# A change to a kernel

A Trainium2 kernel in raw Bass for eight cores. Each change is traced through the code before it is run; then its result is given, and at the end why.

## The inputs

From the reference program:

~~~python
kernel_name = 'mk_sandwich_d1_jaxref_1024_69ee8c'
def setup_inputs(seed: int = 0):
    np.random.seed(seed)
    _w = jnp.asarray
    def _L0_attn_setup():
        import jax, jax.numpy as jnp
        import numpy as np
        B, S, D = (1, 4096, 1024)
        H, W = (16, 512)
        HD = D // H
        key = jax.random.key(seed)
        k1, k2, k3 = jax.random.split(key, 3)
        x = jax.random.normal(k1, (B, S, D), dtype=jnp.float32)
        w_qkv = jax.random.normal(k2, (D, 3 * D), dtype=jnp.float32) * 0.02
        w_out = jax.random.normal(k3, (D, D), dtype=jnp.float32) * 0.02
        return {'x': x, 'w_qkv': w_qkv, 'w_out': w_out}
    _L0_attn_in = _L0_attn_setup()
    def _L0_ffn_setup():
        import jax, jax.numpy as jnp
        import numpy as np
        B, S, D = (1, 2048, 1024)
        I = 2048
        E = 8
        K = 2
        LIMIT = 7.0
        ALPHA = 1.702
        EPS = 1e-05
        def _swiglu(h):
            x_glu = jnp.minimum(h[..., ::2], LIMIT)
            x_lin = jnp.clip(h[..., 1::2], -LIMIT, LIMIT)
            return x_glu * jax.nn.sigmoid(ALPHA * x_glu) * (x_lin + 1.0)
        def _moe(t, gate_w, gate_b, mlp1_w, mlp1_b, mlp2_w, mlp2_b):
            T = t.shape[0]
            logits = t @ gate_w + gate_b
            top_v, top_i = jax.lax.top_k(logits, K)
            probs = jax.nn.softmax(top_v, axis=-1)
            w = jnp.zeros((T, E), t.dtype).at[jnp.arange(T)[:, None], top_i].set(probs)
            def body(acc, ew):
                w1, b1, w2, b2, we = ew
                h = _swiglu(t @ w1 + b1)
                y = h @ w2 + b2
                return (acc + we[:, None] * y, None)
            acc0 = jnp.zeros((T, t.shape[1]), t.dtype)
            acc, _ = jax.lax.scan(body, acc0, (mlp1_w, mlp1_b, mlp2_w, mlp2_b, w.T))
            return acc
        key = jax.random.key(seed)
        ks = jax.random.split(key, 4)
        s = 0.02
        return {'x': jax.random.normal(ks[0], (B, S, D), jnp.float32), 'norm_scale': jnp.ones((D,), jnp.float32), 'gate_w': jax.random.normal(ks[1], (D, E), jnp.float32) * s, 'gate_b': jnp.zeros((E,), jnp.float32), 'mlp1_w': jax.random.normal(ks[2], (E, D, 2 * I), jnp.float32) * s, 'mlp1_b': jnp.zeros((E, 2 * I), jnp.float32), 'mlp2_w': jax.random.normal(ks[3], (E, I, D), jnp.float32) * s, 'mlp2_b': jnp.zeros((E, D), jnp.float32)}
    _L0_ffn_in = _L0_ffn_setup()
    _d = {
        "L0_attn_x": _L0_attn_in["x"],
        "L0_attn_w_qkv": _L0_attn_in["w_qkv"],
        "L0_attn_w_out": _L0_attn_in["w_out"],
        "L0_ffn_norm_scale": _L0_ffn_in["norm_scale"],
        "L0_ffn_gate_w": _L0_ffn_in["gate_w"],
        "L0_ffn_gate_b": _L0_ffn_in["gate_b"],
        "L0_ffn_mlp1_w": _L0_ffn_in["mlp1_w"],
        "L0_ffn_mlp1_b": _L0_ffn_in["mlp1_b"],
        "L0_ffn_mlp2_w": _L0_ffn_in["mlp2_w"],
        "L0_ffn_mlp2_b": _L0_ffn_in["mlp2_b"],
    }
    _x0 = _d["L0_attn_x"]
    _d["L0_attn_x"] = jax.random.normal(jax.random.fold_in(jax.random.key(seed), 1), (8, 2048, 1024), dtype=_x0.dtype)
    del _x0
    return _d
~~~

## The kernel

This version passes the check below. Parts that the changes do not touch are left out, as marked.

~~~python
import numpy as np
# ... lines 2 to 7 stand in the diff
BF16 = mybir.dt.bfloat16
I32 = mybir.dt.int32
AF = mybir.ActivationFunctionType
AX = mybir.AxisListType
S, D, H, HD, W = 2048, 1024, 16, 64, 512
C = S // W
NT = S // 128
# ... lines 15 to 21 stand in the diff
assert NB == E + (2 * S - 1) // B
NU = NB * U
NTH = S // B
SKIP = 1 << 20
SB_END = 229344
EPS, ALPHA, LIMIT, NEG = 1e-5, 1.702, 7.0, -1.0e30
CSAT = float(ALPHA * LIMIT / (1.0 + np.exp(-ALPHA * LIMIT)))
# ... lines 29 to 102 left out
        for i, kind in enumerate(kinds):
# ... lines 104 to 121 left out
def build_nc():
    nc = bass.Bass("TRN2", target_bir_lowering=False, detect_race_conditions=False)
    x_d = nc.dram_tensor("x", [S, D], F32, kind="ExternalInput")
    wqkv_d = nc.dram_tensor("wqkv", [D, 3 * D], F32, kind="ExternalInput")
    wout_d = nc.dram_tensor("wout", [D, D], F32, kind="ExternalInput")
    ns_d = nc.dram_tensor("ns", [1, D], F32, kind="ExternalInput")
# ... lines 128 to 139 stand in the diff
    es = ExitStack()
    def sb(n, sh, dt):
        return es.enter_context(nc.sbuf_tensor(n, sh, dt))
    def sem(n):
        return es.enter_context(nc.semaphore(n))
    gwt = sb("gwt", [128, KC * E], F32)
    gbt = sb("gbt", [128, E], F32)
    idf = sb("idf", [128, 128], F32)
    idb = sb("idb", [128, 128], BF16)
    ust = sb("ust", [128, 128], BF16)
    onesb = sb("onesb", [128, 128], BF16)
    cdesc = sb("cdesc", [128, E], F32)
    cthr = sb("cthr", [128, NTH], F32)
# ... lines 153 to 158 stand in the diff
    mark = sb("mark", [128, 8], F32)
    par_in, xl_in, xr_in = sem("par_in"), [sem(f"xl{i}_in") for i in range(4)], [sem("xr0_in"), sem("xr1_in")]
    wv_in, wqk_in, wo_in = [sem("wv0_in"), sem("wv1_in")], [sem("wqk0_in"), sem("wqk1_in")], sem("wo_in")
    iota_ok, const_ok = sem("iota_ok"), sem("const_ok")
    x1_st, wbf_st = [sem("x10_st"), sem("x11_st")], [sem(f"wbf{i}_st") for i in range(E)]
    lnvar, lninv, t1_ok, t1T_mm, t1f_ok = sem("lnvar"), sem("lninv"), sem("t1_ok"), sem("t1T_mm"), sem("t1f_ok")
    v_mm, v_ok, qp_mm, qp_ok, kp_mm, kp_ok = sem("v_mm"), sem("v_ok"), sem("qp_mm"), sem("qp_ok"), sem("kp_mm"), sem("kp_ok")
    sc_mm, mx_ok, hl_ok, hlT_mm, hlc_ok = sem("sc_mm"), sem("mx_ok"), sem("hl_ok"), sem("hlT_mm"), sem("hlc_ok")
    shr_in = [sem("shr0_in"), sem("shr1_in")]
    k_mm, p_ok, av_mm, rc_ok, ao_ok = sem("k_mm"), sem("p_ok"), sem("av_mm"), sem("rc_ok"), sem("ao_ok")
    o_mm, oe_ok, ovar, oinv, x1_ok = sem("o_mm"), sem("oe_ok"), sem("ovar"), sem("oinv"), sem("x1_ok")
    esA = ExitStack()
    def sA(n, sh, dt):
        return esA.enter_context(nc.sbuf_tensor(n, sh, dt))
    def pA(n):
        return esA.enter_context(nc.psum_tensor(n, [128, 512], F32))
# ... lines 175 to 238 left out
    def pool_attn(e):
        e.iota(icol[:, :], [[0, 1]], channel_multiplier=1,
               allow_small_or_imprecise_dtypes=True).then_inc(iota_ok, 1)
        e.iota(irow[:, :], [[1, 128]], channel_multiplier=0,
               allow_small_or_imprecise_dtypes=True).then_inc(iota_ok, 1)
        e.iota(cdesc[:, :], [[-1, E]], base=E, channel_multiplier=0,
               allow_small_or_imprecise_dtypes=True).then_inc(iota_ok, 1)
        e.iota(cthr[:, :], [[B, NTH]], channel_multiplier=0,
               allow_small_or_imprecise_dtypes=True).then_inc(iota_ok, 1)
        e.iota(cle[:, :], [[1, E], [-1, E]], channel_multiplier=0,
               allow_small_or_imprecise_dtypes=True).then_inc(iota_ok, 1)
        e.iota(cblk[:, :], [[1, NB]], channel_multiplier=0,
               allow_small_or_imprecise_dtypes=True).then_inc(iota_ok, 1)
        e.iota(cpj[:, :], [[128, U]], channel_multiplier=1,
# ... lines 253 to 258 stand in the diff
        for h in range(2):
            e.dma_start(out=vdst[:, :, h * 512:(h + 1) * 512],
                        in_=wsrc[:, :, 2 * D + h * 512:2 * D + (h + 1) * 512]).then_inc(wv_in[h], 16)
            for m in (0, D):
                e.dma_start(out=wdst[:, :, m + h * 512:m + (h + 1) * 512],
                            in_=wsrc[:, :, m + h * 512:m + (h + 1) * 512]).then_inc(wqk_in[h], 16)
# ... lines 265 to 277 stand in the diff
        e.tensor_scalar(ust[:, :], irow[:, :], icol[:, :], None, OP.is_gt)
        e.memset(onesb[:, :], 1.0)
        e.memset(cthr[:, 0:1], -1.0)
        e.tensor_scalar(cle[:, :], cle[:, :], 0.0, None, OP.is_ge)
# ... lines 282 to 289 left out
        for what, *a in ORDER:
# ... lines 291 to 302 left out
            elif what == "lnapply":
# ... lines 304 to 308 left out
                e.tensor_scalar(t1tm[:, (j % 2) * D:(j % 2 + 1) * D], xln[:, j * D:(j + 1) * D],
                                lmv[:, 4 * j:4 * j + 1], lmv[:, 4 * j + 3:4 * j + 4],
                                OP.subtract, OP.mult).then_inc(t1_ok, 1)
# ... lines 312 to 325 left out
            elif what == "q":
# ... lines 327 to 329 left out
                e.tensor_reduce(mxv[:, 8 * (g % 2) + n:8 * (g % 2) + n + 1], psS[:, klo:512 + 128 * (n % 4 + 1)],
                                AX.X, OP.max).then_inc(mx_ok, 1)
            elif what == "shift":
# ... lines 333 to 339 left out
                e.scalar_tensor_tensor(hl[:, 8:16], m, -1.0, hl[:, 0:8], OP.mult, OP.subtract).then_inc(hl_ok, 1)
# ... lines 341 to 346 left out
            elif what == "ao":
# ... lines 348 to 353 left out
                e.tensor_tensor(aout[r, s0:s0 + W], psO[hh][r, :], rec[r, :], OP.mult).then_inc(ao_ok, 1)
# ... lines 355 to 374 left out
    def act_attn(e):
        for what, *a in ORDER:
            if what == "lnrstd":
# ... lines 378 to 381 left out
                e.activation(lmv[:, 4 * j + 3:4 * j + 4], lmv[:, 4 * j + 3:4 * j + 4], AF.Exp, scale=-0.5).then_inc(lninv, 1)
            elif what == "orstd":
# ... lines 384 to 387 left out
                e.activation(ost[:, 15:16], ost[:, 15:16], AF.Exp, scale=-0.5).then_inc(oinv, 1)
# ... lines 389 to 399 left out
            elif what == "vevict":
                c, half, j = a
                e.wait_ge(v_mm, 8 * c + 4 * half + j + 1)
                if c >= 2:
                    e.wait_ge(av_mm, KCUM[KC * (c - 1) + 4 * half + 4])
# ... lines 405 to 407 left out
                e.copy(dst[:, :, 128:192], src[:, :, 1, :]).then_inc(v_ok, 1)
            elif what == "oevict":
# ... lines 410 to 414 left out
                e.copy(tmpa[:, h * 512:(h + 1) * 512], out_bank(c, j, h)).then_inc(oe_ok, 1)
# ... lines 416 to 424 left out
            elif what == "rec":
# ... lines 426 to 433 left out
                e.activation(rec[r, :], rec[r, :], AF.Exp, scale=-1.0).then_inc(rc_ok, 1)
    def pe_attn(e):
        e.wait_ge(const_ok, 1)
        last = {}
        for what, *a in ORDER:
# ... lines 439 to 449 left out
            elif what in ("qp", "kp"):
                g, kc = a
# ... lines 452 to 459 left out
                mm = e.matmul(psP[0][:, :], wqk[:, m:m + 128], t1fm[c % 2][:, kc * W:(kc + 1) * W],
                              start=(kc == 0), stop=(kc == KC - 1))
                if kc == KC - 1:
                    mm.then_inc(qp_mm if what == "qp" else kp_mm, 1)
            elif what == "v":
                c, half, j, kc = a
                if kc == 0:
# ... lines 467 to 469 left out
                    e.wait_ge(wv_in[half], 16)
                    last[1] = (v_ok, 8 * c + 4 * half + j + 1)
                mm = e.matmul(psP[1][:, :], t1fm[c % 2][:, kc * W + j * 128:kc * W + (j + 1) * 128],
                              wvb[:, kc * D + half * 512:kc * D + (half + 1) * 512],
                              start=(kc == 0), stop=(kc == KC - 1))
                if kc == KC - 1:
                    mm.then_inc(v_mm, 1)
            elif what == "o":
# ... lines 478 to 488 left out
                mm = e.matmul(out_bank(c, j, h), aout[:, s0 + j * 128:s0 + (j + 1) * 128],
                              woutb[:, dk * D + h * 512:dk * D + (h + 1) * 512],
                              start=(dk == 0), stop=(dk == KC - 1))
                if dk == KC - 1:
                    mm.then_inc(o_mm, 1)
# ... lines 494 to 512 left out
            elif what == "shiftT":
# ... lines 514 to 516 left out
                e.transpose(psSb[0:16, 0:128], hl[:, :], idb[:, :]).then_inc(hlT_mm, 1)
            elif what == "k":
# ... lines 519 to 529 left out
                mm = e.matmul(psT[u % 2][:, qs:512], kaug[:, h0:h0 + 128], qaug[:, q0 + qs:q0 + W],
                              start=True, stop=(kq < 4))
                if kq >= 4:
                    mm = e.matmul(psT[u % 2][:, qs:qs + 128], idb[:, :], mkb[:, :], start=False, stop=True)
                mm.then_inc(k_mm, 1)
# ... lines 535 to 555 left out
        blk.tensor(pe_attn)
    esA.close()
    esB = ExitStack()
# ... lines 559 to 600 stand in the diff
        o += -(-(4 if dt != BF16 else 2) * w // 32) * 32
        return t
    o, scr, scr_end = scr, o, o
    sm = {}
# ... lines 605 to 625 stand in the diff
    psY = esB.enter_context(nc.psum_tensor("psY", [128, 1024], F32))
    ns_in, xst_ok, xri_ok, xv2_ok, xsi_ok = sem("ns_in"), sem("xst_ok"), sem("xri_ok"), sem("xv2_ok"), sem("xsi_ok")
    xs_ok, q_ok, t2_ok, xn_ok, qT_mm, qTa_ok, qTb_ok, g_mm = (sem("xs_ok"), sem("q_ok"), sem("t2_ok"), sem("xn_ok"), sem("qT_mm"),
                                                             sem("qTa_ok"), sem("qTb_ok"), sem("g_mm"))
    gd_ok, ge_ok, mb_ok, rank_mm, oh_ok, lst_mm, idx_ok = (sem("gd_ok"), sem("ge_ok"), sem("mb_ok"), sem("rank_mm"), sem("oh_ok"),
                                                          sem("lst_mm"), sem("idx_ok"))
# ... lines 632 to 644 stand in the diff
    def v8(t):
        return t[:, :].rearrange("p (t e) -> p t e", e=E)
    def turn_h(m):
        return m + 1 + min(-(-m // U), NB - 1)
    def turn_x(b):
        return 0 if b == 0 else turn_h(U * (b - 1)) + 1
    def sp_moe(e):
        for i in range(2):
            e.wait_ge(x1_st[i], 8 * NT)
        for cc in range(C):
            e.dma_start(out=xres[:, cc * 4 * D:(cc + 1) * 4 * D].rearrange("p (t d) -> p t d", d=D),
                        in_=x1_d[cc * W:(cc + 1) * W, :].rearrange("(t p) d -> p t d", p=128)).then_inc(x1r_in[cc], 16)
        e.dma_start(out=nsb[:, :], in_=ns_d[0:1, :].broadcast_to([128, D])).then_inc(ns_in, 16)
        for tt in range(NT):
            e.wait_ge(t2_ok, tt + 1)
            e.dma_start(out=t2_d[tt * 128:(tt + 1) * 128, :], in_=t2r[tt % 2][:, :]).then_inc(t2_st[tt % 2], 16)
# ... lines 661 to 697 stand in the diff
        for h in range(2):
# ... lines 699 to 753 stand in the diff
            if tt >= 2:
                e.wait_ge(qTa_ok, tt - 1)
                e.wait_ge(qTb_ok, tt - 1)
            for kc in range(KC):
                tr = e.transpose(psU[tt % 2][:, kc * 128:(kc + 1) * 128], qb[tt % 2][:, kc * 128:(kc + 1) * 128], idf[:, :])
# ... lines 759 to 764 left out
        for s in range(1, NT):
            e.matmul(psV[1][:, s * E:NT * E], onesb[:, :], mb[:, 0:(NT - s) * E], start=False, stop=(s == NT - 1))
        for tt in range(NT):
            mm = e.matmul(psY[:, 0:E], onesb[:, :], mb[:, tt * E:(tt + 1) * E], start=(tt == 0), stop=(tt == NT - 1))
        mm.then_inc(rank_mm, 1)
        e.wait_ge(oh_ok, 1)
        for i in range(2 * NT):
            mm = e.matmul(psY[:, 512:512 + 6 * NB], ohr[:, i * 128:(i + 1) * 128], rhs[:, i * 6 * NB:(i + 1) * 6 * NB],
# ... lines 773 to 781 stand in the diff
                pe_hT(e, n - 1)
            if n % U == 1 and n // U + 1 < NB:
                pe_xT(e, n // U + 1)
    def pe_gate(e, tt):
        e.wait_ge(qTa_ok, tt + 1)
        e.wait_ge(qTb_ok, tt + 1)
        for kc in range(KC):
            mm = e.matmul(psV[0][:, tt * E:(tt + 1) * E], qT[tt % 2][:, kc * 128:(kc + 1) * 128],
                          gwt[:, kc * E:(kc + 1) * E], start=(kc == 0), stop=(kc == KC - 1))
# ... lines 791 to 816 stand in the diff
        e.wait_ge(h_ok, m + 1)
        if k >= 2:
            e.wait_ge(tev_ok, k - 1)
        for c in range(4):
            tr = e.transpose(psV[k % 2][:, :].bitcast(BF16)[:, c * 128:(c + 1) * 128], ht[m % 2][:, c * 128:(c + 1) * 128], idb[:, :])
        tr.then_inc(hT_mm, 1)
# ... lines 823 to 835 stand in the diff
        e.wait_ge(xst_ok, 1)
        e.activation(sm["rr"][:, :], sm["va"][:, :], AF.Ln)
        e.drain()
        e.activation(xrr[:, :], sm["rr"][:, :], AF.Exp, scale=-0.5).then_inc(xri_ok, 1)
        e.wait_ge(xv2_ok, 1)
        e.activation(sm["vr"][:, :], sm["vr"][:, :], AF.Ln)
        e.drain()
        e.activation(sm["vr"][:, :], sm["vr"][:, :], AF.Exp, scale=-0.5).then_inc(xsi_ok, 1)
        e.wait_ge(xs_ok, 1)
        for tt in range(NT):
# ... lines 846 to 848 left out
            e.activation(t2r[tt % 2][:, :], qb[tt % 2][:, :], AF.Copy, scale=sm["ss"][:, tt:tt + 1]).then_inc(t2_ok, 1)
# ... lines 850 to 852 left out
            e.copy(qT[tt % 2][:, 512:1024], psU[tt % 2][:, 512:1024]).then_inc(qTb_ok, 1)
            if tt >= 2:
                e.wait_ge(xn_st[tt % 2], 16 * (tt // 2))
            e.activation(xnr[tt % 2][:, :], xres[:, tt * D:(tt + 1) * D], AF.Identity, scale=xrr[:, tt:tt + 1],
                         bias=xmr[:, tt:tt + 1]).then_inc(xn_ok, 1)
        e.wait_ge(gd_ok, 1)
        e.activation(sm["dd"][:, :], sm["dd"][:, :], AF.Exp).then_inc(ge_ok, 1)
        act_xfm(e, 0)
        for n in range(NU + 1):
            b, u = divmod(n, U)
            if n < NU:
                e.wait_ge(g_ok, n + 1)
                e.activation(gt[n % 2][:, :], gt[n % 2][:, :], AF.Silu, scale=ALPHA).then_inc(su_ok, 1)
# ... lines 866 to 874 stand in the diff
                act_weigh(e, b - 1)
        act_weigh(e, NB - 1)
        for tt in range(NT):
            e.wait_ge(zv_ok, tt + 1)
            e.activation(frr[:, tt:tt + 1], frr[:, tt:tt + 1], AF.Ln)
            e.drain()
            e.activation(frr[:, tt:tt + 1], frr[:, tt:tt + 1], AF.Exp, scale=-0.5).then_inc(zi_ok, 1)
            if tt >= 1:
                act_norm(e, tt - 1)
# ... lines 884 to 894 stand in the diff
    def dve_moe(e):
        s = {n: t[:, :] for n, t in sm.items()}
        for tt in range(NT):
            if tt % 4 == 0:
                e.wait_ge(x1r_in[tt // 4], 16)
            e.bn_stats(sm["st6"][:, 12 * tt:12 * tt + 6], xres[:, tt * D:tt * D + 512])
            e.bn_stats(sm["st6"][:, 12 * tt + 6:12 * tt + 12], xres[:, tt * D + 512:(tt + 1) * D])
        e.drain()
        for tt in range(NT):
# ... lines 904 to 915 left out
        e.tensor_tensor(s["ss"], s["vr"], xrr[:, :], OP.mult).then_inc(xs_ok, 1)
        e.wait_ge(ns_in, 16)
        for tt in range(NT + 1):
            if tt < NT:
# ... lines 920 to 922 left out
                e.scalar_tensor_tensor(qb[tt % 2][:, :], xres[:, tt * D:(tt + 1) * D], xmv[:, 2 * tt:2 * tt + 1],
                                       nsb[:, :], OP.subtract, OP.mult).then_inc(q_ok, 1)
            if tt >= 1:
# ... lines 926 to 928 left out
                e.tensor_copy(qT[(tt - 1) % 2][:, 0:512], psU[(tt - 1) % 2][:, 0:512]).then_inc(qTa_ok, 1)
# ... lines 930 to 950 left out
        e.tensor_tensor(s["dd"], s["mx2"], s["mx"], OP.subtract).then_inc(gd_ok, 1)
# ... lines 952 to 968 left out
        e.tensor_copy(whi[:, :], s["wgt"])
        e.drain()
        e.tensor_tensor(s["wrem"], s["wgt"], whi[:, :], OP.subtract)
        e.drain()
        e.tensor_copy(wmi[:, :], s["wrem"])
        e.drain()
        e.tensor_tensor(s["wrem"], s["wrem"], wmi[:, :], OP.subtract)
        e.drain()
        e.tensor_copy(wlo[:, :], s["wrem"])
# ... lines 978 to 983 left out
        e.tensor_reduce(s["nbk"], nk8[:, :].rearrange("p (e j) -> p e j", j=NTH), AX.X, OP.add)
        e.drain()
        e.tensor_tensor(v8(sm["nkm"]), v8(cle), s["nbk"].unsqueeze(1).broadcast_to([128, E, E]), OP.mult)
        e.drain()
        e.tensor_reduce(s["incl"], v8(sm["nkm"]), AX.X, OP.add)
        e.drain()
        e.tensor_tensor(s["bas"], s["incl"], s["nbk"], OP.subtract)
        e.tensor_scalar(s["tot"], s["incl"][:, E - 1:E], -1.0, None, OP.add)
        e.drain()
        e.scalar_tensor_tensor(v8(sm["pp"]), s["bas"].unsqueeze(1).broadcast_to([128, NT, E]), float(B),
                               v8(psV[1][:, 0:NT * E]), OP.mult, OP.add)
        e.drain()
        e.tensor_tensor(s["oh1"], s["oh1"], s["pp"], OP.mult)
        e.tensor_tensor(s["oh2"], s["oh2"], s["pp"], OP.mult)
        e.drain()
        e.tensor_reduce(s["pf"][:, 0:NT], oh1, AX.X, OP.add)
# ... lines 1000 to 1005 stand in the diff
        e.drain()
        e.tensor_copy(s["bf"], blki[:, :])
        e.tensor_copy(s["rf"], rowi[:, :])
        e.drain()
        NI = 2 * NT
        e.tensor_tensor(ohr[:, :].rearrange("p (i r) -> p i r", r=128), s["rf"].unsqueeze(2).broadcast_to([128, NI, 128]),
                        irow[:, :].unsqueeze(1).broadcast_to([128, NI, 128]), OP.is_equal)
# ... lines 1013 to 1022 left out
        e.tensor_scalar(s["bm"], cblk[:, :], s["tot"], None, OP.min)
        e.drain()
        e.tensor_tensor(v8(sm["bc8"]), b8(s["bm"], NB), s["incl"].unsqueeze(1).broadcast_to([128, NB, E]), OP.is_ge)
        e.drain()
        e.tensor_reduce(s["ebf"], v8(sm["bc8"]), AX.X, OP.add)
        e.memset(s["skp"][:, 0:1], 0.0)
        e.drain()
        e.tensor_tensor(s["skp"][:, 1:NB], s["ebf"][:, 1:NB], s["ebf"][:, 0:NB - 1], OP.is_equal)
# ... lines 1031 to 1048 stand in the diff
        l6 = s["lst"].rearrange("p (k b) -> p k b", b=NB)
        e.scalar_tensor_tensor(s["tokf"], l6[:, 1, :], 128.0, l6[:, 0, :], OP.mult, OP.add)
        e.tensor_scalar(s["emp"], l6[:, 2, :], -1.0, 1.0, OP.mult, OP.add)
        e.tensor_tensor(l6[:, 3, :], l6[:, 3, :], l6[:, 4, :], OP.add)
        e.drain()
        e.tensor_copy(gidx[:, :], s["tokf"])
        e.tensor_scalar(l6[:, 4, :], s["emp"], float(S), None, OP.mult)
        e.tensor_tensor(wsl[:, :], l6[:, 3, :], l6[:, 5, :], OP.add)
        e.drain()
        e.tensor_tensor(s["tokf"], s["tokf"], l6[:, 4, :], OP.add)
        e.drain()
        e.scalar_tensor_tensor(s["tokf"], s["emp"], icol[:, :], s["tokf"], OP.mult, OP.add)
# ... lines 1061 to 1072 stand in the diff
            e.wait_ge(su_ok, n + 1)
            if n >= 2:
                e.wait_ge(hT_mm, n - 1)
            e.drain()
            e.scalar_tensor_tensor(ht[n % 2][:, :], g[:, :], CSAT, l[:, :], OP.min, OP.mult).then_inc(h_ok, 1)
            if u == 1 and b >= 1:
# ... lines 1079 to 1086 stand in the diff
            e.bn_aggr(fmv[:, 2 * tt:2 * tt + 2], fst[:, 12 * tt:12 * tt + 12])
            e.drain()
            e.tensor_scalar(frr[:, tt:tt + 1], fmv[:, 2 * tt + 1:2 * tt + 2], EPS, None, OP.add).then_inc(zv_ok, 1)
# ... lines 1090 to 1092 left out
    def dve_mean(e, tt):
        e.wait_ge(zi_ok, tt + 1)
        e.scalar_tensor_tensor(fmr[:, tt:tt + 1], fmv[:, 2 * tt:2 * tt + 1], -1.0, frr[:, tt:tt + 1],
                               OP.mult, OP.mult).then_inc(zm_ok, 1)
# ... lines 1097 to 1106 stand in the diff
        blk.sync(sp_moe)
        blk.gpsimd(pool_moe)
        blk.vector(dve_moe)
# ... lines 1110 to 1115 left out
def _host_layout(L0_attn_x, L0_attn_w_qkv, L0_attn_w_out, L0_ffn_norm_scale,
# ... lines 1117 to 1121 left out
    w2 = np.asarray(L0_ffn_mlp2_w, np.float32)
    b1 = np.asarray(L0_ffn_mlp1_b, np.float32)
    def cols(a):
        return a.reshape(E, KC, 128, U, 512).transpose(0, 3, 2, 1, 4)
# ... lines 1126 to 1132 stand in the diff
        "ns": f(np.asarray(L0_ffn_norm_scale, np.float32).reshape(1, D)),
        "gatew": f(np.asarray(L0_ffn_gate_w, np.float32).reshape(KC, 128, E)
                   .transpose(1, 0, 2).reshape(128, KC * E)),
        "gateb": f(np.tile(np.asarray(L0_ffn_gate_b, np.float32)[None, :], (128, 1))),
        "wup": f(wup),
        "wdn": f(wdn),
# ... lines 1139 to 1150 left out
~~~

## The check

Each version is built for the chip and then run in the instruction-level simulator with its race detector on. The run must end, and the outputs must be finite and agree with the reference within bounds. A version can fail by a data race, a semaphore race, a deadlock, NaN or inf, wrong values, a read of memory that it has not written, or a refusal by the build. The simulator fills memory that was never written with NaN and refuses most reads of bytes that still belong to an earlier tile. The race detector takes semaphore waits and drains, with what follows from them, as order. Queue order serves between TensorE's matmuls and transposes, except in the row-tile case below; on another engine it does not order a compute instruction's write after an earlier compute instruction's read, whatever the distance. It also counts as data races, when nothing orders them, two engines on one PSUM bank and 32-partition quadrant, reads included; two matmuls from different row tiles of one tiling mode into one bank and quadrant; and two Pool instructions in which different Q7 cores both read or both write the same 16 partitions, the cores being counted from each operand's start partition. A wait on an engine's compute instruction covers its earlier compute instructions. Most reads of SBUF or PSUM bytes last written under another tensor's name are refused, padding included.

## Change 1, to the kernel above

~~~diff
--- before.py
+++ after.py
@@ -2,6 +2,7 @@
 import concourse.bass as bass
 import concourse.mybir as mybir
 from concourse.bass_utils import run_bass_kernel_spmd
+from concourse.bass import ds
 from concourse.alu_op_type import AluOpType as OP
 from contextlib import ExitStack
 F32 = mybir.dt.float32
@@ -15,7 +16,7 @@
 KC = D // 128
 E, IH = 8, 2048
 HC = IH // 128
-U = 4
+U, NP = 4, 2
 UW, DW = KC * 1024, 4 * D
 B = 128
 NB = 39
@@ -128,12 +129,12 @@
     gw_d = nc.dram_tensor("gatew", [128, KC * E], F32, kind="ExternalInput")
     gb_d = nc.dram_tensor("gateb", [128, E], F32, kind="ExternalInput")
     wup_d = nc.dram_tensor("wup", [E * U * 128, UW], F32, kind="ExternalInput")
-    wdn_d = nc.dram_tensor("wdn", [E * U * 128, DW], F32, kind="ExternalInput")
+    wdn_d = nc.dram_tensor("wdn", [E * NP * 128, 2 * DW], F32, kind="ExternalInput")
     b1_d = nc.dram_tensor("b1", [E * 2, 2 * 1024], F32, kind="ExternalInput")
     b2_d = nc.dram_tensor("b2", [E, D], F32, kind="ExternalInput")
     y_d = nc.dram_tensor("y", [S, D], F32, kind="ExternalOutput")
     wub_d = nc.dram_tensor("wub", [E * U * 128, UW], BF16)
-    wdb_d = nc.dram_tensor("wdb", [E * U * 128, DW], BF16)
+    wdb_d = nc.dram_tensor("wdb", [E * NP * 128, 2 * DW], BF16)
     t2_d = nc.dram_tensor("t2", [S, D], BF16)
     zt_d = nc.dram_tensor("zt", [S + B, D], F32)
     x1_d = nc.dram_tensor("x1", [S, D], F32)
@@ -153,6 +154,7 @@
     cle = sb("cle", [128, E * E], F32)
     cblk = sb("cblk", [128, NB], F32)
     cpj = sb("cpj", [128, U], F32)
+    cpow = sb("cpow", [128, 40], F32)
     ctt = sb("ctt", [128, 2 * NT], F32)
     irow = sb("irow", [128, 128], F32)
     icol = sb("icol", [128, 1], F32)
@@ -253,6 +255,9 @@
                allow_small_or_imprecise_dtypes=True).then_inc(iota_ok, 1)
         e.iota(ctt[:, :], [[0, 2], [1, NT]], channel_multiplier=0,
                allow_small_or_imprecise_dtypes=True).then_inc(iota_ok, 1)
+        for b in range(40):
+            op = e.memset(cpow[:, b:b + 1], float(1 << (b % 20)) if b < NB else 0.0)
+        op.then_inc(iota_ok, 1)
         wsrc = wqkv_d[:, :].rearrange("(k p) m -> p k m", p=128)
         wdst = wqk[:, :].rearrange("p (k m) -> p k m", k=KC)
         vdst = wvb[:, :].rearrange("p (k m) -> p k m", k=KC)
@@ -265,13 +270,13 @@
         e.dma_start(out=woutb[:, :].rearrange("p (k m) -> p k m", k=KC),
                     in_=wout_d[:, :].rearrange("(k p) m -> p k m", p=128)).then_inc(wo_in, 16)
         for i in range(E):
-            r0 = i * U * 128
-            e.dma_start(out=wub_d[r0:r0 + U * 128, :], in_=wup_d[r0:r0 + U * 128, :],
+            r0, r1 = i * NP * 128, i * U * 128
+            e.dma_start(out=wub_d[r1:r1 + U * 128, :], in_=wup_d[r1:r1 + U * 128, :],
                         max_dma_last_dim=8192).then_inc(wbf_st[i], 16)
-            e.dma_start(out=wdb_d[r0:r0 + U * 128, :], in_=wdn_d[r0:r0 + U * 128, :],
+            e.dma_start(out=wdb_d[r0:r0 + NP * 128, :], in_=wdn_d[r0:r0 + NP * 128, :],
                         max_dma_last_dim=8192).then_inc(wbf_st[i], 16)
     def dve_attn(e):
-        e.wait_ge(iota_ok, 8)
+        e.wait_ge(iota_ok, 9)
         e.tensor_scalar(mqb[:, :], irow[:, :], icol[:, :], NEG, OP.is_gt, OP.mult)
         e.tensor_scalar(mkb[:, :], irow[:, :], icol[:, :], NEG, OP.is_lt, OP.mult)
         e.tensor_scalar(idf[:, :], irow[:, :], icol[:, :], None, OP.is_equal)
@@ -559,42 +564,41 @@
     def at(n, sh, dt, off):
         return nc.alloc_sbuf_tensor_at(n, sh, dt, offset=off)
     base = nc.lookup_mloc(mark.name).addr + 32
-    wup = [at(f"wup{u}", [128, UW], BF16, base + u * 2 * UW) for u in range(U)]
-    o = base + U * 2 * UW
-    wdn = [at(f"wdn{u}", [128, DW], BF16, o + u * 2 * DW) for u in range(U)]
-    o += U * 2 * DW
-    NZ = 12
-    zin = [at(f"zin{i}", [128, D], F32, o + i * 4096) for i in range(NZ)]
-    o += 4 * UW + 4 * DW
+    wupd = at("wupd", [128, 2 * U * UW], BF16, base)
+    o = base + 4 * U * UW
+    wdn = [at(f"wdn{j}", [128, 2 * DW], BF16, o + j * 4 * DW) for j in range(NP)]
+    dn0 = o
+    o += NP * 4 * DW
     b1bc = at("b1bc", [128, U * 1024], F32, o)
     xnr = [at(f"xnr{i}", [128, D], F32, o + i * 4096) for i in range(2)]
     t2r = [at(f"t2r{i}", [128, D], BF16, o + 8192 + i * 2048) for i in range(2)]
     o += U * 4096
     b2bc = at("b2bc", [128, D], F32, o)
     o += 4096
-    xtm = [at(f"xtm{i}", [128, D], BF16, o + i * 2048) for i in range(3)]
-    o += 3 * 2048
+    xtm = [at(f"xtm{i}", [128, D], BF16, o + i * 2048) for i in range(2)]
+    o += 2 * 2048
     xfm = [at(f"xfm{i}", [128, KC * B], BF16, o + i * 2048) for i in range(2)]
     o += 2 * 2048
     scr = o
     gt = [at(f"gt{i}", [128, 512], F32, o + i * 2048) for i in range(2)]
     o += 2 * 2048
-    lt = [at(f"lt{i}", [128, 512], F32, o + i * 2048) for i in range(2)]
-    o += 2 * 2048
+    lt = at("lt", [128, 512], F32, o)
+    o += 2048
     ht = [at(f"ht{i}", [128, 512], BF16, o + i * 1024) for i in range(2)]
     o += 2 * 1024
-    hf = [at(f"hf{i}", [128, 4 * B], BF16, o + i * 1024) for i in range(3)]
-    o += 3 * 1024
-    ysb = [at(f"ysb{i}", [128, D], F32, o + i * 4096) for i in range(2)]
-    o += 2 * 4096
-    xres = at("xres", [128, NT * D], F32, base)
-    qb = [at(f"qb{i}", [128, D], F32, base + U * 2 * UW + i * 4096) for i in range(2)]
-    qT = [at(f"qT{i}", [128, D], F32, base + U * 2 * UW + 8192 + i * 4096) for i in range(2)]
-    nsb = at("nsb", [128, D], F32, base + U * 2 * UW + 16384)
-    ohr = at("ohr", [128, 2 * NT * 128], BF16, base + 4 * UW)
-    rhs = at("rhs", [128, 2 * NT * 6 * NB], BF16, base + 4 * UW + 8192)
-    assert 8192 + 2 * NT * 6 * NB * 2 <= 4 * UW
+    hf = [at(f"hf{i}", [128, 4 * B], BF16, o + i * 1024) for i in range(2)]
+    o += 2 * 1024
+    ysb = at("ysb", [128, D], F32, o)
+    o += 4096
+    half = base + 2 * U * UW
+    xres = at("xres", [128, NT * D], F32, half)
+    qb = [at(f"qb{i}", [128, D], F32, dn0 + i * 4096) for i in range(2)]
+    qT = [at(f"qT{i}", [128, D], F32, dn0 + 8192 + i * 4096) for i in range(2)]
+    nsb = at("nsb", [128, D], F32, dn0 + 16384)
+    ohr = at("ohr", [128, 2 * NT * 128], BF16, half)
+    rhs = at("rhs", [128, 2 * NT * 6 * NB], BF16, half + 8192)
     x1b = [at(f"x1b{i}", [128, D], F32, base + i * 4096) for i in range(NT)]
+    zin = [at(f"zin{i}", [128, D], F32, half + i * 4096) for i in range(NT)]
     def keep(n, w, dt):
         nonlocal o
         t = at(n, [128, w], dt, o)
@@ -605,21 +609,23 @@
     for n, w in (("st6", NT * 12), ("mv", NT * 2), ("va", NT), ("rr", NT), ("vr", NT), ("ss", NT),
                  ("lg", NT * E), ("oh1", NT * E), ("oh2", NT * E), ("ky", NT * E), ("ky2", NT * E), ("mx", NT), ("kx", NT),
                  ("mx2", NT), ("kx2", NT), ("dd", NT), ("pp", NT * E), ("pf", 2 * NT), ("bf", 2 * NT), ("rf", 2 * NT), ("ne", E),
-                 ("nkm", E * E), ("nbk", E), ("incl", E), ("bas", E), ("tot", 1), ("bm", NB), ("bc8", NB * E),
-                 ("ebf", NB), ("skp", NB), ("wr", NB), ("b2f", NB), ("wrem", 2 * NT), ("wgt", 2 * NT),
+                 ("nkm", E * E), ("nbk", E), ("incl", E), ("bas", E), ("tot", 1), ("bm", NB), ("bc8", NB * E), ("pq", NB * E),
+                 ("ebf", NB), ("skp", NB), ("wr", NB), ("nb", NB), ("kk", NB), ("par", 40), ("msk", 40), ("m2", 2), ("b2f", NB), ("wrem", 2 * NT), ("wgt", 2 * NT),
                  ("lst", 6 * NB), ("tokf", NB), ("emp", NB)):
         sm[n] = keep(n, w, F32)
     nk8 = keep("nk8", E * NTH, F32)
-    wif, b1f = keep("wif", NB * U, F32), keep("b1f", NB * 2, F32)
+    dnf, b1f = keep("dnf", NB * NP, F32), keep("b1f", NB * 2, F32)
+    ebi = keep("ebi", NB, I32)
     whi, wmi, wlo = keep("whi", 2 * NT, BF16), keep("wmi", 2 * NT, BF16), keep("wlo", 2 * NT, BF16)
     mb = keep("mb", NT * E, BF16)
     posi, blki, rowi = keep("posi", 2 * NT, I32), keep("blki", 2 * NT, I32), keep("rowi", 2 * NT, I32)
-    assert o <= scr_end
+    assert o <= scr_end, (o, scr_end)
+    o = scr
+    fst, fmv, frr, fmr = keep("fst", NT * 12, F32), keep("fmv", NT * 2, F32), keep("frr", NT, F32), keep("fmr", NT, F32)
     o = scr_end
-    widx, b1i, b2i = keep("widx", NB * U, I32), keep("b1i", NB * 2, I32), keep("b2i", NB, I32)
+    dni, upi, mski, b1i, b2i = keep("dni", NB * NP, I32), keep("upi", NB * 2 * U, I32), keep("mski", 2, I32), keep("b1i", NB * 2, I32), keep("b2i", NB, I32)
     gidx, sidx, wsl = keep("gidx", NB, I32), keep("sidx", NB, I32), keep("wsl", NB, F32)
     xmv, xrr, xmr = keep("xmv", 2 * NT, F32), keep("xrr", NT, F32), keep("xmr", NT, F32)
-    fst, fmv, frr, fmr = keep("fst", NT * 12, F32), keep("fmv", NT * 2, F32), keep("frr", NT, F32), keep("fmr", NT, F32)
     assert o <= SB_END
     psU = [esB.enter_context(nc.psum_tensor(f"psU{i}", [128, 1024], F32)) for i in range(2)]
     psV = [esB.enter_context(nc.psum_tensor(f"psV{i}", [128, 512], F32)) for i in range(2)]
@@ -632,13 +638,13 @@
     t2_st, xn_st = [sem("t20_st"), sem("t21_st")], [sem("xn0_st"), sem("xn1_st")]
     x1r_in = [sem(f"x1r{i}_in") for i in range(C)]
     b1_in, b2_in = [sem("b10_in"), sem("b11_in")], sem("b2_in")
-    up_in, dn_in = [sem(f"up{u}_in") for u in range(U)], [sem(f"dn{u}_in") for u in range(U)]
-    xtm_in = [sem(f"xtm{i}_in") for i in range(3)]
+    up_in, dn_in, nxt_ok = [sem(f"up{u}_in") for u in range(U)], [sem(f"dn{j}_in") for j in range(NP)], sem("nxt_ok")
+    xtm_in = [sem(f"xtm{i}_in") for i in range(2)]
     xT_mm, hT_mm, tev_ok = sem("xT_mm"), sem("hT_mm"), sem("tev_ok")
     up_mm, g_ok, l_ok, su_ok, h_ok, dn_mm, ye_ok, yw_ok = (sem("up_mm"), sem("g_ok"), sem("l_ok"), sem("su_ok"), sem("h_ok"),
                                                           sem("dn_mm"), sem("ye_ok"), sem("yw_ok"))
     zt_st = sem("zt_st")
-    x1_in, z_in = [sem(f"x1{i}_in") for i in range(C)], [sem(f"z{i}_in") for i in range(NZ)]
+    x1_in, z_in = [sem(f"x1{i}_in") for i in range(C)], [sem(f"z{i}_in") for i in range(NT)]
     zv_ok, zi_ok, zm_ok, zn_ok, out_ok, out_st = sem("zv_ok"), sem("zi_ok"), sem("zm_ok"), sem("zn_ok"), sem("out_ok"), sem("out_st")
     def b8(t, n=NT):
         return t.unsqueeze(2).broadcast_to([128, n, E])
@@ -661,37 +667,45 @@
             e.wait_ge(xn_ok, tt + 1)
             e.dma_start(out=zt_d[tt * 128:(tt + 1) * 128, :], in_=xnr[tt % 2][:, :]).then_inc(xn_st[tt % 2], 16)
         for tt in range(NT):
+            if tt == 0:
+                e.wait_ge(up_mm, (NB - 1) * U)
             if tt % 4 == 0:
-                e.wait_ge(up_mm, (NB - 1) * U + tt // 4 + 1)
+                e.wait_ge(up_in[tt // 4], 16 + 32 * (NB - 1))
             e.dma_start(out=x1b[tt][:, :], in_=x1_d[tt * 128:(tt + 1) * 128, :]).then_inc(x1_in[tt // 4], 16)
         e.wait_ge(zt_st, 16 * NB)
-        for tt in range(NZ):
+        for tt in range(NT):
             e.dma_start(out=zin[tt][:, :], in_=zt_d[tt * 128:(tt + 1) * 128, :]).then_inc(z_in[tt], 16)
         for tt in range(NT):
             e.wait_ge(out_ok, tt + 1)
             e.dma_start(out=y_d[tt * 128:(tt + 1) * 128, :], in_=x1b[tt][:, :]).then_inc(out_st, 16)
-            if tt + NZ < NT:
-                e.dma_start(out=zin[tt][:, :], in_=zt_d[(tt + NZ) * 128:(tt + NZ + 1) * 128, :]).then_inc(z_in[tt], 16)
         e.wait_ge(out_st, 16 * NT)
     def pool_moe(e):
-        w_most, b1_most, b2_most = e.to_reg(E * U * 128 - 1), e.to_reg(2 * E - 1), e.to_reg(E - 1)
+        up_most, dn_most, b1_most, b2_most = e.to_reg(E * U * 128 - 1), e.to_reg(E * NP * 128 - 1), e.to_reg(2 * E - 1), e.to_reg(E - 1)
         def fetch(dst, table, idx, most, done):
             e.indirect_dma_start(out=dst, out_offset=None, in_=table[:, :], in_offset=bass.IndirectOffsetOnAxis(ap=idx, axis=0),
                                  bounds_check=most, oob_is_err=False).then_inc(done, 16)
         def tokens(b):
-            e.indirect_dma_start(out=xtm[b % 3][:, :], out_offset=None, in_=t2_d[:, :],
-                                 in_offset=bass.IndirectOffsetOnAxis(ap=gidx[:, b:b + 1], axis=0)).then_inc(xtm_in[b % 3], 16)
+            e.indirect_dma_start(out=xtm[b % 2][:, :], out_offset=None, in_=t2_d[:, :],
+                                 in_offset=bass.IndirectOffsetOnAxis(ap=gidx[:, b:b + 1], axis=0)).then_inc(xtm_in[b % 2], 16)
         def add_rows(b):
             e.wait_ge(yw_ok, b + 1)
             if b >= 1:
                 e.wait_ge(zt_st, 16 * b)
             e.indirect_dma_start(out=zt_d[:, :], out_offset=bass.IndirectOffsetOnAxis(ap=sidx[:, b:b + 1], axis=0),
-                                 in_=ysb[b % 2][:, :], in_offset=None, compute_op=OP.add).then_inc(zt_st, 16)
+                                 in_=ysb[:, :], in_offset=None, compute_op=OP.add).then_inc(zt_st, 16)
+        def ahead(b, u):
+            e.wait_ge(up_mm, b * U + u + 1)
+            e.wait_ge(up_in[u], 16 + 32 * b)
+            for p in range(2):
+                v = (2 * b + p) * U + u
+                fetch(wupd[:, (p * U + u) * UW:(p * U + u + 1) * UW], wub_d, upi[:, v:v + 1], up_most, up_in[u])
         e.wait_ge(wbf_st[0], 32)
+        for u in range(U):
+            e.dma_start(out=wupd[:, u * UW:(u + 1) * UW], in_=wub_d[u * 128:(u + 1) * 128, :]).then_inc(up_in[u], 16)
         e.wait_ge(g_mm, NT)
+        for j in range(NP):
+            e.dma_start(out=wdn[j][:, :], in_=wdb_d[j * 128:(j + 1) * 128, :]).then_inc(dn_in[j], 16)
         e.wait_ge(xn_ok, NT)
-        for u in range(U):
-            e.dma_start(out=wdn[u][:, :], in_=wdb_d[u * 128:(u + 1) * 128, :]).then_inc(dn_in[u], 16)
         for i in range(2):
             e.wait_ge(t2_st[i], 8 * NT)
             e.wait_ge(xn_st[i], 8 * NT)
@@ -699,55 +713,40 @@
             e.dma_start(out=b1bc[:, h * 2048:(h + 1) * 2048],
                         in_=b1_d[h:h + 1, :].broadcast_to([128, 2048])).then_inc(b1_in[h], 16)
         e.dma_start(out=b2bc[:, :], in_=b2_d[0:1, :].broadcast_to([128, D])).then_inc(b2_in, 16)
-        for u in range(U):
-            if u == 2:
-                e.wait_ge(lst_mm, 1)
-            e.dma_start(out=wup[u][:, :], in_=wub_d[u * 128:(u + 1) * 128, :]).then_inc(up_in[u], 16)
         e.wait_ge(idx_ok, 1)
         tokens(0)
         tokens(1)
+        e.wait_ge(nxt_ok, 1)
         for b in range(NB):
             nb = b + 1
+            if 1 < nb < E:
+                e.wait_ge(wbf_st[nb], 32)
+            if b + 2 < NB:
+                e.wait_ge(xT_mm, b + 1)
+                tokens(b + 2)
             if nb < NB:
-                if nb < E:
-                    e.wait_ge(wbf_st[nb], 32)
-            if b >= 1:
-                e.wait_ge(dn_mm, (b - 1) * U + 3)
-                fetch(wdn[2][:, :], wdb_d, widx[:, b * U + 2:b * U + 3], w_most, dn_in[2])
-            if b + 2 < NB:
-                if b >= 1:
-                    e.wait_ge(xT_mm, b)
-                tokens(b + 2)
-            if b >= 1:
-                e.wait_ge(dn_mm, (b - 1) * U + 4)
-                fetch(wdn[3][:, :], wdb_d, widx[:, b * U + 3:b * U + 4], w_most, dn_in[3])
-            if nb < NB:
-                e.wait_ge(up_mm, b * U + 1)
-                fetch(wup[0][:, :], wub_d, widx[:, nb * U:nb * U + 1], w_most, up_in[0])
-                e.wait_ge(up_mm, b * U + 2)
-                fetch(wup[1][:, :], wub_d, widx[:, nb * U + 1:nb * U + 2], w_most, up_in[1])
+                ahead(b, 0)
+                ahead(b, 1)
                 e.wait_ge(l_ok, b * U + 2)
                 fetch(b1bc[:, 0:2048], b1_d, b1i[:, 2 * nb:2 * nb + 1], b1_most, b1_in[0])
             if b >= 1:
+                e.wait_ge(dn_mm, b * U)
+                fetch(wdn[1][:, :], wdb_d, dni[:, NP * b + 1:NP * b + 2], dn_most, dn_in[1])
                 add_rows(b - 1)
                 e.wait_ge(ye_ok, b)
                 fetch(b2bc[:, :], b2_d, b2i[:, b:b + 1], b2_most, b2_in)
             if nb < NB:
-                e.wait_ge(up_mm, b * U + 3)
-                fetch(wup[2][:, :], wub_d, widx[:, nb * U + 2:nb * U + 3], w_most, up_in[2])
-                e.wait_ge(dn_mm, b * U + 1)
-                fetch(wdn[0][:, :], wdb_d, widx[:, nb * U:nb * U + 1], w_most, dn_in[0])
-                e.wait_ge(up_mm, b * U + 4)
-                fetch(wup[3][:, :], wub_d, widx[:, nb * U + 3:nb * U + 4], w_most, up_in[3])
+                ahead(b, 2)
                 e.wait_ge(dn_mm, b * U + 2)
-                fetch(wdn[1][:, :], wdb_d, widx[:, nb * U + 1:nb * U + 2], w_most, dn_in[1])
+                fetch(wdn[0][:, :], wdb_d, dni[:, NP * nb:NP * nb + 1], dn_most, dn_in[0])
+                ahead(b, 3)
                 e.wait_ge(l_ok, b * U + 4)
                 fetch(b1bc[:, 2048:4096], b1_d, b1i[:, 2 * nb + 1:2 * nb + 2], b1_most, b1_in[1])
         add_rows(NB - 1)
         for tt in range(NT):
             e.wait_ge(x1_in[tt // 4], 64)
             e.wait_ge(zn_ok, tt + 1)
-            e.tensor_tensor(x1b[tt][:, :], x1b[tt][:, :], zin[tt % NZ][:, :], OP.add).then_inc(out_ok, 1)
+            e.tensor_tensor(x1b[tt][:, :], x1b[tt][:, :], zin[tt][:, :], OP.add).then_inc(out_ok, 1)
     def pe_moe(e):
         for tt in range(NT):
             e.wait_ge(q_ok, tt + 1)
@@ -773,9 +772,20 @@
                           start=(i == 0), stop=(i == 2 * NT - 1))
         mm.then_inc(lst_mm, 1)
         pe_xT(e, 0)
+        e.wait_ge(nxt_ok, 1)
+        masks = [nc.values_load(mski[0:1, i:i + 1], engines=[mybir.EngineType.PE], min_val=0, max_val=(1 << 20) - 1,
+                                skip_runtime_bounds_check_because="20 bits summed from zeros and ones") for i in range(2)]
         for n in range(NU + 2):
+            if n % U == 0 and n < NU:
+                b = n // U
+                bits = masks[b // 20] >> (b % 20) if b % 20 else masks[b // 20]
+                odd = bits & 1
+                side = odd * (U * UW)
             if n < NU:
-                pe_up(e, n)
+                pe_up(e, n, side)
+                if n % U == U - 1:
+                    for x in ([bits] if b % 20 else []) + [odd, side]:
+                        e.free_register(e.to_reg(x))
             if n >= 2:
                 pe_down(e, n - 2)
             if 1 <= n <= NU:
@@ -791,26 +801,30 @@
         mm.then_inc(g_mm, 1)
     def pe_xT(e, b):
         k = turn_x(b)
-        e.wait_ge(xtm_in[b % 3], 16 * (b // 3 + 1))
+        e.wait_ge(xtm_in[b % 2], 16 * (b // 2 + 1))
         if k >= 2:
             e.wait_ge(tev_ok, k - 1)
         else:
             e.wait_ge(idx_ok, 1)
         for kc in range(KC):
             tr = e.transpose(psV[k % 2][:, :].bitcast(BF16)[:, kc * 128:(kc + 1) * 128],
-                             xtm[b % 3][:, kc * 128:(kc + 1) * 128], idb[:, :])
+                             xtm[b % 2][:, kc * 128:(kc + 1) * 128], idb[:, :])
         tr.then_inc(xT_mm, 1)
-    def pe_up(e, n):
+    def pe_up(e, n, side):
         b, u = divmod(n, U)
         if u == 0:
             e.wait_ge(tev_ok, turn_x(b) + 1)
-        e.wait_ge(up_in[u], 16 * (b + 1))
+        e.wait_ge(up_in[u], 16 + 32 * b)
         if n >= 2:
             e.wait_ge(l_ok, n - 1)
         for g in range(2):
             for kc in range(KC):
+                shift = u * UW + kc * 1024 + g * 512
+                at_w = side + shift
                 mm = e.matmul(psU[n % 2][:, g * 512:(g + 1) * 512], xfm[b % 2][:, kc * B:(kc + 1) * B],
-                              wup[u][:, kc * 1024 + g * 512:kc * 1024 + (g + 1) * 512], start=(kc == 0), stop=(kc == KC - 1))
+                              wupd[:, ds(at_w, 512)], start=(kc == 0), stop=(kc == KC - 1))
+                for x in ([at_w] if shift else []) + [at_w * 2, at_w * 2 + base]:
+                    e.free_register(e.to_reg(x))
         mm.then_inc(up_mm, 1)
     def pe_hT(e, m):
         k = turn_h(m)
@@ -823,13 +837,13 @@
     def pe_down(e, m):
         b, u = divmod(m, U)
         e.wait_ge(tev_ok, turn_h(m) + 1)
-        e.wait_ge(dn_in[u], 16 * (b + 1))
+        e.wait_ge(dn_in[u // 2], 16 * (b + 1))
         if u == 0 and b >= 1:
             e.wait_ge(ye_ok, b)
         for c in range(4):
             for t in range(2):
-                mm = e.matmul(psY[:, t * 512:(t + 1) * 512], hf[m % 3][:, c * B:(c + 1) * B],
-                              wdn[u][:, c * D + t * 512:c * D + (t + 1) * 512],
+                mm = e.matmul(psY[:, t * 512:(t + 1) * 512], hf[m % 2][:, c * B:(c + 1) * B],
+                              wdn[u // 2][:, u % 2 * DW + c * D + t * 512:u % 2 * DW + c * D + (t + 1) * 512],
                               start=(u == 0 and c == 0), stop=(u == U - 1 and c == 3))
         mm.then_inc(dn_mm, 1)
     def act_moe(e):
@@ -866,9 +880,9 @@
             if n >= 1:
                 m = n - 1
                 e.wait_ge(hT_mm, m + 1)
-                if m >= 3:
-                    e.wait_ge(dn_mm, m - 2)
-                e.copy(hf[m % 3][:, :], psV[turn_h(m) % 2][:, :].bitcast(BF16)[:, 0:512]).then_inc(tev_ok, 1)
+                if m >= 2:
+                    e.wait_ge(dn_mm, m - 1)
+                e.copy(hf[m % 2][:, :], psV[turn_h(m) % 2][:, :].bitcast(BF16)[:, 0:512]).then_inc(tev_ok, 1)
             if u == 1 and b + 1 < NB:
                 act_xfm(e, b + 1)
             if u == 2 and 1 <= b:
@@ -884,11 +898,11 @@
         act_norm(e, NT - 1)
     def act_norm(e, tt):
         e.wait_ge(zm_ok, tt + 1)
-        e.activation(zin[tt % NZ][:, :], zin[tt % NZ][:, :], AF.Identity, scale=frr[:, tt:tt + 1],
+        e.activation(zin[tt][:, :], zin[tt][:, :], AF.Identity, scale=frr[:, tt:tt + 1],
                      bias=fmr[:, tt:tt + 1]).then_inc(zn_ok, 1)
     def act_weigh(e, b):
         e.wait_ge(ye_ok, b + 1)
-        e.activation(ysb[b % 2][:, :], ysb[b % 2][:, :], AF.Copy, scale=wsl[:, b:b + 1]).then_inc(yw_ok, 1)
+        e.activation(ysb[:, :], ysb[:, :], AF.Copy, scale=wsl[:, b:b + 1]).then_inc(yw_ok, 1)
     def act_xfm(e, b):
         e.wait_ge(xT_mm, b + 1)
         e.copy(xfm[b % 2][:, :], psV[turn_x(b) % 2][:, :].bitcast(BF16)).then_inc(tev_ok, 1)
@@ -1000,6 +1014,7 @@
         e.tensor_reduce(s["pf"][:, NT:2 * NT], oh2, AX.X, OP.add)
         e.drain()
         e.tensor_copy(posi[:, :], s["pf"])
+        e.wait_ge(xn_ok, NT)
         e.drain()
         e.tensor_scalar(blki[:, :], posi[:, :], 7, None, OP.arith_shift_right)
         e.tensor_scalar(rowi[:, :], posi[:, :], 127, None, OP.bitwise_and)
@@ -1031,18 +1046,18 @@
         e.drain()
         e.tensor_scalar(s["skp"], s["skp"], float(SKIP), None, OP.mult)
         e.drain()
-        e.scalar_tensor_tensor(s["wr"], s["ebf"], float(U * 128), s["skp"], OP.mult, OP.add)
+        e.scalar_tensor_tensor(s["wr"], s["ebf"], float(NP * 128), s["skp"], OP.mult, OP.add)
         e.tensor_tensor(s["b2f"], s["ebf"], s["skp"], OP.add)
         bh = b1f[:, :].rearrange("p (b h) -> p b h", h=2)
         e.scalar_tensor_tensor(bh[:, :, 0], s["ebf"], 2.0, s["skp"], OP.mult, OP.add)
         e.drain()
         e.tensor_scalar(bh[:, :, 1], bh[:, :, 0], 1.0, None, OP.add)
-        e.tensor_tensor(wif[:, :].rearrange("p (b u) -> p b u", u=U), s["wr"].unsqueeze(2).broadcast_to([128, NB, U]),
-                        cpj[:, :].unsqueeze(1).broadcast_to([128, NB, U]), OP.add)
+        e.tensor_tensor(dnf[:, :].rearrange("p (b j) -> p b j", j=NP), s["wr"].unsqueeze(2).broadcast_to([128, NB, NP]),
+                        cpj[:, 0:NP].unsqueeze(1).broadcast_to([128, NB, NP]), OP.add)
         e.tensor_copy(b2i[:, :], s["b2f"])
         e.drain()
         e.tensor_copy(b1i[:, :], b1f[:, :])
-        e.tensor_copy(widx[:, :], wif[:, :])
+        e.tensor_copy(dni[:, :], dnf[:, :])
         e.wait_ge(lst_mm, 1)
         e.tensor_copy(s["lst"], psY[:, 512:512 + 6 * NB])
         e.drain()
@@ -1061,12 +1076,56 @@
         e.drain()
         e.tensor_copy(sidx[:, :], s["tokf"])
         e.drain().then_inc(idx_ok, 1)
+        eq = v8(sm["bc8"])
+        per_e = irow[:, 0:E].unsqueeze(1).broadcast_to([128, NB, E])
+        e.tensor_tensor(eq, b8(s["ebf"], NB), per_e, OP.is_equal)
+        e.tensor_copy(ebi[:, :], s["ebf"])
+        e.memset(s["par"][:, NB:40], 0.0)
+        e.drain()
+        e.tensor_scalar(ebi[:, :], ebi[:, :], 1, None, OP.bitwise_and)
+        e.tensor_tensor(v8(sm["pq"]), eq, s["nbk"].unsqueeze(1).broadcast_to([128, NB, E]), OP.mult)
+        e.tensor_tensor(eq, eq, s["bas"].unsqueeze(1).broadcast_to([128, NB, E]), OP.mult)
+        e.drain()
+        e.tensor_copy(s["par"][:, 0:NB], ebi[:, :])
+        e.tensor_reduce(s["nb"], v8(sm["pq"]), AX.X, OP.add)
+        e.tensor_reduce(s["kk"], eq, AX.X, OP.add)
+        e.drain()
+        e.tensor_tensor(s["msk"], s["par"], cpow[:, :], OP.mult)
+        e.tensor_tensor(s["kk"], cblk[:, :], s["kk"], OP.subtract)
+        e.drain()
+        e.tensor_reduce(s["m2"], s["msk"].rearrange("p (i b) -> p i b", b=20), AX.X, OP.add)
+        e.tensor_scalar(s["kk"], s["kk"], -4.0, None, OP.mult)
+        e.drain()
+        e.tensor_copy(mski[:, :], s["m2"])
+        s["cv"], s["cw"], upf = s["bc8"][:, 0:NB * U], s["bc8"][:, NB * U:2 * NB * U], s["pq"]
+        cv, cw = [s[n].rearrange("p (b u) -> p b u", u=U) for n in ("cv", "cw")]
+        for u in range(U):
+            e.scalar_tensor_tensor(cv[:, :, u], s["nb"], float(u), s["kk"], OP.mult, OP.add)
+        e.drain()
+        e.tensor_scalar(s["cw"], s["cv"], 4.0, None, OP.is_ge)
+        e.drain()
+        e.scalar_tensor_tensor(s["cv"], s["cv"], 0.0, s["cw"], OP.is_ge, OP.subtract)
+        e.tensor_scalar(s["kk"], s["ebf"], float(U * 128), float(U * 128 + SKIP), OP.mult, OP.add)
+        e.tensor_scalar(s["msk"][:, 0:NB], s["par"][:, 0:NB], -1.0, 1.0, OP.mult, OP.add)
+        e.drain()
+        up4 = upf.rearrange("p (b q u) -> p b q u", q=2, u=U)
+        for p, w in ((0, "par"), (1, "msk")):
+            e.tensor_tensor(up4[:, :, p, :], cv, s[w][:, 0:NB].unsqueeze(2).broadcast_to([128, NB, U]), OP.mult)
+        e.tensor_tensor(cw, s["kk"].unsqueeze(2).broadcast_to([128, NB, U]),
+                        cpj[:, :].unsqueeze(1).broadcast_to([128, NB, U]), OP.add)
+        e.drain()
+        for p in range(2):
+            e.scalar_tensor_tensor(up4[:, :, p, :], up4[:, :, p, :], -float(SKIP), cw, OP.mult, OP.add)
+        e.drain()
+        e.tensor_copy(upi[:, :], upf)
+        e.drain().then_inc(nxt_ok, 1)
         for n in range(NU):
             b, u = divmod(n, U)
-            ps, g, l = psU[n % 2], gt[n % 2], lt[n % 2]
+            ps, g, l = psU[n % 2], gt[n % 2], lt
             e.wait_ge(up_mm, n + 1)
             e.wait_ge(b1_in[u // 2], 16 * (b + 1))
             e.tensor_tensor(g[:, :], ps[:, 0:512], b1bc[:, u * 1024:u * 1024 + 512], OP.add).then_inc(g_ok, 1)
+            e.drain()
             e.scalar_tensor_tensor(l[:, :], ps[:, 512:1024], 1.0, b1bc[:, u * 1024 + 512:(u + 1) * 1024], OP.add, OP.add).then_inc(l_ok, 1)
             e.drain()
             e.tensor_scalar(l[:, :], l[:, :], 1.0 - LIMIT, 1.0 + LIMIT, OP.max, OP.min)
@@ -1079,8 +1138,8 @@
                 dve_y(e, b - 1)
         dve_y(e, NB - 1)
         for tt in range(NT):
-            z = zin[tt % NZ]
-            e.wait_ge(z_in[tt % NZ], 16 * (tt // NZ + 1))
+            z = zin[tt]
+            e.wait_ge(z_in[tt], 16)
             e.bn_stats(fst[:, 12 * tt:12 * tt + 6], z[:, 0:512])
             e.bn_stats(fst[:, 12 * tt + 6:12 * tt + 12], z[:, 512:1024])
             e.drain()
@@ -1097,10 +1156,10 @@
     def dve_y(e, b):
         e.wait_ge(dn_mm, (b + 1) * U)
         e.wait_ge(b2_in, 16 * (b + 1))
-        if b >= 2:
-            e.wait_ge(zt_st, 16 * (b - 1))
+        if b >= 1:
+            e.wait_ge(zt_st, 16 * b)
         for t in range(2):
-            op = e.scalar_tensor_tensor(ysb[b % 2][:, t * 512:(t + 1) * 512], psY[:, t * 512:(t + 1) * 512],
+            op = e.scalar_tensor_tensor(ysb[:, t * 512:(t + 1) * 512], psY[:, t * 512:(t + 1) * 512],
                                         1.0 / ALPHA, b2bc[:, t * 512:(t + 1) * 512], OP.mult, OP.add)
         op.then_inc(ye_ok, 1)
     with nc.Block(no_gpsimd_drain=True) as blk:
@@ -1126,7 +1185,7 @@
     def bias(a):
         return a.reshape(E, U, 512)
     wup = np.stack([cols(w1[:, :, 0::2]), cols(w1[:, :, 1::2])], axis=4).reshape(E * U * 128, UW)
-    wdn = w2.reshape(E, U, 4, 128, D).transpose(0, 1, 3, 2, 4).reshape(E * U * 128, DW)
+    wdn = w2.reshape(E, U, 4, 128, D).transpose(0, 1, 3, 2, 4).reshape(E, NP, 2, 128, DW).transpose(0, 1, 3, 2, 4).reshape(E * NP * 128, 2 * DW)
     shared = {
         "wqkv": f(np.asarray(L0_attn_w_qkv, np.float32)),
         "wout": f(np.asarray(L0_attn_w_out, np.float32)),
~~~

### Trace

1. Hunks in order.
 - Imports: `ds`. Constants: `NP = 2`.
 - DRAM: `wdn`/`wdb` become [2048, 8192].
 - `cpow` is added, written by Pool memsets; `iota_ok` goes from 8 to 9.
 - Conversion DMAs: row ranges `r0`, `r1`.
 - SBUF map: `wupd` with two sides, paired `wdn`, two `xtm`, one `lt`, two `hf`, one `ysb`. `xres`/`ohr`/`rhs`/`zin` move to `half`, and `fst` moves to `scr`.
 - Index tensors: `dni`, `upi`, `mski`, `ebi`, `pq`, `par`, `msk`. Semaphore `nxt_ok` is added.
 - SP: new waits before the `x1b` loads, and 16 `zin` tiles.
 - Pool: `ahead`, changed fetch order, changed `wbf_st` wait.
 - PE: masks in registers and a dynamic weight offset.
 - ACT: `hf`, `zin`, `ysb` indexing. DVE: `upi` computation, a drain in the loop, the `dve_y` wait. Host: `wdn` layout.

2. Space. `wupd` takes 131072 bytes, `wdn` 32768, `b1bc` 16384, `b2bc` 4096, `xtm` 4096 and `xfm` 4096, so `scr` = base+192512. Then gt 4096, lt 2048, ht 2048, hf 2048, ysb 4096 give `scr_end` = base+206848. The scratch tensors sum to 12992 of 14336. Those above `scr_end` take 320+1248+32+320+160+480+256 = 2816, ending at base+209664. The persistent tensors through `mark` come to 2976 bytes. With about 16384 reserved below, the top is about 229,100, under 229344, so it fits narrowly.

3. Overlays. `xres` spans `half` to `half`+65536 = `dn0`. The early `wupd` loads write only side 0, below `half`. `wdn` loads follow `g_mm` ≥ 16. That wait covers the `q_ok`, `qTa_ok` and `qTb_ok` producers, hence the readers of qb, qT and nsb. `ohr` lands on `xres`; the added `e.wait_ge(xn_ok, NT)` closes ACT's reads.

4. Is the fetch schedule arithmetically right? `cv` = nb*u − 4k, flagged when 0 ≤ cv < 4, so k = floor(nb*u/4), which is below nb. Each unit of the next expert is fetched exactly once. For k=0, u=0 the flag is always set. The row is ebf*512+512+128u+p. Side 0 uses `par`, side 1 uses 1−`par`. Expert 7 gives rows from 4096, above the bound 4095, so they are skipped. The values stay below 2^24 and are exact in fp32.

5. DVE chain for `upi`. `bc8` is reused as eq, then as cv and cw (156+156 = 312 columns). Each of these reuses stands behind a drain. `kk` is read by the cv ops, drained, then rewritten. `par` is complete: columns 0:39 by the copy, 39:40 by the memset. `mski` sums distinct powers below 2^20.

6. `up_in` counting. Block b waits 16+32b. `ahead(b,u)` waits `up_mm` ≥ 4b+u+1 and `up_in[u]` ≥ 16+32b, then adds 32. For b=0: 16, then 48. For the last, b=37: total 16+32·38, which SP and block 38 both wait for. No increment can race a wait.

7. Can `x1b` overwrite side 0 while block 38 reads? SP waits only `up_mm` ≥ 152. Block 38 has `bm` = min(38, tot), which names the last used expert. With random routing that is expert 7, odd, hence side 1 at `half`. Units 0..3 of `x1b` lie below `half`. Resolved addresses are disjoint. `zin` on side 1 waits for `zt_st` = 16·39, which follows every matmul.

8. Ring reductions. `hf[m % 2]` waits `dn_mm` ≥ m−1, so down(m−2) is done. PE issues that at n=m, before hT(m) at n=m+1, so there is no cycle. `tokens(b+2)` waits `xT_mm` ≥ b+1. `lt`: the STT read of n−1 is separated from the write at n by the added drain after `g_ok`. `ysb`: `dve_y(b)` waits `zt_st` ≥ 16b, matching `add_rows(b-1)`.

9. Deadlock at b=1. `ahead(1,1)` needs up_mm 6. `dn_mm` ≥ 4 comes from down(3) at n=5. `add_rows(0)` needs `yw_ok` 1 from ACT at n=6, which needs `ye_ok` 1 from DVE at n=5. PE's down(4) at n=6 needs `dn_in[0]` = 32, fetched in b=0 after `dn_mm` 2. `wdn[1]` is fetched before `add_rows`. It progresses.

10. `fst` and the others are written under their own names before reading.

11. Conversion waits. `wub_d` expert i is written by Pool DMAs incrementing `wbf_st[i]` by 16 twice. The removed code waited `wbf_st[nb]` for nb=1..7. The new line is `if 1 < nb < E`. At b=0, nb=1 gives no wait. Yet `ahead(0,0)` fetches expert 1's unit 0 into side 1 by step 4: rows 512..639 of `wub_d`. Does another wait cover `wbf_st[1]`? `pool_moe` waits `wbf_st[0]`, `g_mm`, `t2_st`, `xn_st`, `idx_ok`, `xn_ok`, `nxt_ok`. None is fed by the conversion of expert 1. `pool_attn` issues those DMAs last and prints no wait on them.

12. Does queue order rescue it? Under DMA: Bandwidth & Descriptors the Trainium skill says that a DMA reading bytes an earlier DMA wrote is not ordered by the same queue or engine; only its completion semaphore is. Experts 2 to 7 are covered, since block b has expert ≤ b and fetches at most expert b+1. Only expert 1 is bare. The wdn fetch at nb=1 reads nothing if block 1 is still expert 0, which is so with about 512 tokens per expert.

13. Weighing. The dynamic weight reads on PE are ordered by `up_in` and `up_mm`. The builder's handling of the registers cannot be seen. The unordered DRAM write of `wub_d` rows 512..639 against the fetch in `ahead(0,0)` exists on every schedule, even if the conversion is long finished by then. Hidden lines could hold a wait on `wbf_st[1]`, but the removed wait was the visible one. The forecast is a data race on DRAM.

Verdict before the run: it fails with a data race (chance of passing: 17 in 100).

### Result

The version passed the check. It also gave the right result on a Trainium2 chip.

## Why change 1 passed

A near version failed with a data race:

~~~text
RaceCondition: Single-core race (core 0)
WRITE(x1b0_8752) without proper synchronization with prior op WRITE(wupd_8723) that updates up0_in to 1216, but this WRITE only waited on up0_in >= 1200. Both are SDMA packets (numbered per (queue, engine) ring, over the whole run, in the order their producers registered them): prior is packets on SWDGE queue 0 (qPoolDynamic) engines 0,1,2,3,4,5,6,7,8,9,10,11,12,13,14,15 (#586 on engine 0); current is packets on HWDGE queue of SP (qSPDynamicHW) engines 0,1,2,3,4,5,6,7,8,9,10,11,12,13,14,15 (#151 on engine 0): different DMA queues, and nothing but a waited semaphore orders packets across queues [cut]
[cut]
~~~

From that version to this one:

~~~diff
--- before.py
+++ after.py
@@ -670,4 +670,6 @@
             if tt == 0:
                 e.wait_ge(up_mm, (NB - 1) * U)
+            if tt % 4 == 0:
+                e.wait_ge(up_in[tt // 4], 16 + 32 * (NB - 1))
             e.dma_start(out=x1b[tt][:, :], in_=x1_d[tt * 128:(tt + 1) * 128, :]).then_inc(x1_in[tt // 4], 16)
         e.wait_ge(zt_st, 16 * NB)
~~~

The easiest break is the end, where SP loads `x1b` over side 0 of `wupd`. `x1b[0]` to `x1b[3]` cover 16384 bytes from `base`, exactly unit 0 of side 0.

The near version had only `e.wait_ge(up_mm, (NB - 1) * U)`, that is 152. That implies PE's block 37 wait, `16 + 32 * b` = 1200, the value in the message. `ahead(37, 0)` then issues two more fetches into unit 0: p = 0 raises `up_in[0]` to 1216 and p = 1 to 1232. The message names a `wupd` write to 1216, likely the p = 0 fetch, against `x1b0`, on different DMA queues. The added `e.wait_ge(up_in[tt // 4], 16 + 32 * (NB - 1))` asks for 1232, after both have landed, for each unit in turn.

The dropped wait on `wbf_st[1]` is harmless. `ahead(0, u)` waits `up_in[u]` ≥ 16, raised by direct loads issued on the Pool queue after every conversion DMA. The Trainium skill ("DMA: Bandwidth & Descriptors") says that all 16 engines post a SWDGE DMA's increments, and that each lands only after every earlier write from its engine. So expert 1's converted rows have landed. That the detector applies this same rule is likely, since it passed.

PE's block 38 reads need only side 1, given that the last used expert is odd.

The trace in hindsight. Step 11 went wrong. It asked "Does another wait cover `wbf_st[1]`?" and listed Pool's waits without the one inside `ahead`: `e.wait_ge(up_in[u], 16 + 32 * b)`. Step 6 had already counted that wait as 16 for block 0. It assumed that only the conversion's own semaphore could show its completion.

Step 12 cited the rule that a shared queue does not order a dependent DMA. It left out the strongly ordered increment, though a later DMA's increment was in fact waited for. The conversions in `pool_attn` precede the `up_in` loads in `pool_moe`, both on Pool, so the printed code showed the cover.

Step 13's "exists on every schedule" falls with it, and the passing version has no such fault.

Step 6 did meet the wait that the near version lacked, but step 7 then said "SP waits only `up_mm` ≥ 152", contradicting it. Step 7's disjointness for block 38 rests on the last block being expert 7's.

To carry over. When a wait on a Pool DMA is dropped, check whether a full wait on a later Pool DMA's semaphore already covers the earlier writes. When another queue reuses a prefetch buffer, compare its wait with the final count of the last prefetch, not with the count the consumer reached.
